# A change to a kernel

A Trainium2 kernel in Tile for eight cores. Each change is traced through the code before it is run; then its result is given, and at the end why.

## The inputs

From the reference program:

~~~python
kernel_name = 'mk_adj_preln_d4_adj_r2_86c03c'
~~~

The reference program's inputs, by name, type and shape, before any split over the cores:

~~~text
x: bfloat16 [4096, 64]
adj: bfloat16 [4096, 4096]
L0_gnn_t: bfloat16 [1]
L1_gnn_weight: bfloat16 [64, 64]
L2_gnn_W: bfloat16 [64, 64]
L2_gnn_b: bfloat16 [64]
L3_gnn_W_gat: bfloat16 [64, 64]
L3_gnn_a_gat: bfloat16 [128, 1]
L3_gnn_w_ih_e: bfloat16 [192, 128]
L3_gnn_w_hh_e: bfloat16 [192, 64]
L3_gnn_b_ih_e: bfloat16 [192]
L3_gnn_b_hh_e: bfloat16 [192]
L3_gnn_w_ih_n: bfloat16 [192, 64]
L3_gnn_w_hh_n: bfloat16 [192, 64]
L3_gnn_b_ih_n: bfloat16 [192]
L3_gnn_b_hh_n: bfloat16 [192]
~~~

## The kernel

This version passes the check below. Lines that stand in the diff are not repeated here, as marked.

~~~python
import concourse.bass as bass
from concourse import mybir
BF = mybir.dt.bfloat16
F32 = mybir.dt.float32
ALU = mybir.AluOpType
ACT = mybir.ActivationFunctionType
EPS = 1e-5
NEG = -9.0e15
ABSENT = 3.0e38
def input_shard_spec():
    ax = ("core_a", "core_b", "hbm")
    return {"adj": (ax, None), "x": (ax, None)}
def kernel(tc, ins, outs):
    nc = tc.nc
    V, S, G, T = nc.vector, nc.scalar, nc.gpsimd, nc.tensor
    adj, x, out = ins["adj"], ins["x"], outs[0]
    with (
        tc.sbuf_pool(name="sb", bufs=1) as sb,
        tc.psum_pool(name="ps", bufs=1) as pp,
    ):
        def bank(i, shape, dt=F32, name="pk"):
            return pp.tile(shape, dt, name=name, tag=f"bank{i}")
        h0g = sb.tile([128, 8, 256], BF, name="h0g")
        h1g = sb.tile([128, 8, 256], BF, name="h1g")
# ... lines 25 to 40 stand in the diff
    adj_v = adj[:, :].rearrange("(p m) c -> p m c", m=4)
    def load_chunk(i):
        hf, r = divmod(i, 8)
        return nc.sync.dma_start(out=nat[hf][:, r], in_=adj_v[:, 2 * hf : 2 * hf + 2, 512 * r : 512 * (r + 1)])
    w1 = sb.tile([128, 64], BF, name="w1")
    w2 = sb.tile([128, 64], BF, name="w2")
    b2 = sb.tile([128, 64], BF, name="b2")
    wg = sb.tile([128, 64], BF, name="wg")
    a12 = sb.tile([64, 2], BF, name="a12")
    wie = sb.tile([96, 2, 128], BF, name="wie")
    whe = sb.tile([96, 2, 64], BF, name="whe")
    win = sb.tile([96, 2, 64], BF, name="win")
# ... lines 53 to 221 stand in the diff
    rH = sb.tile([65, 2, 256], BF, name="rH")
# ... lines 223 to 285 stand in the diff
            T.matmul(acc[0:64, 128 * j : 128 * j + 128], lhsT=h3[:, m, :], rhs=dI[:, i, m, :], start=False, stop=False)
    def signed_product(b0, mats, i, name):
        acc = [bank(b0 + hf, [128, 256], name=f"{name}{hf}") for hf in range(2)]
        for hf in range(2):
            product(acc[hf], mats[hf], pieces(h3g, 0), True, False)
            diag_fix(acc[hf], i, hf)
# ... lines 292 to 312 stand in the diff
    G.tensor_scalar(out=cnt[:, :, 2], in0=cT[:], scalar1=-1.0, scalar2=4096.0, op0=ALU.mult, op1=ALU.add)
    has = sb.tile([128, 4, 3], F32, name="has")
    off = sb.tile([128, 4, 3], F32, name="off")
    ev3 = sb.tile([128, 4, 3], F32, name="ev3")
# ... lines 317 to 405 stand in the diff
~~~

## The check

Each version is built for the chip and then run in the instruction-level simulator with its race detector on. The run must end, and the outputs must be finite and agree with the reference within bounds. A version can fail by a data race, a semaphore race, a deadlock, NaN or inf, wrong values, a read of memory that it has not written, or a refusal by the build. The simulator fills memory that was never written with NaN and refuses most reads of bytes that still belong to an earlier tile. Tile gives a tile its slot at its first write; tiles of one tag take their slots in the order in which the code first writes them, while other ready work may be reordered; a deadlock over slots is found when the kernel is built.

## Change 1, to the kernel above

~~~diff
--- before.py
+++ after.py
@@ -25,16 +25,22 @@
         h2g = [sb.tile([128, 8, 128], BF, name=f"h2g{i}") for i in range(2)]
         h3g = [sb.tile([128, 8, 128], BF, name=f"h3g{i}") for i in range(2)]
         og = [sb.tile([128, 8, 128], BF, name=f"og{i}") for i in range(2)]
-        with tc.collective(
-            replica_groups=[list(range(8))],
-            shared_outs=[t[:] for t in (h0g, h1g, *h2g, *h3g, *og)],
-            sems=8,
-        ) as cc:
+        E = mybir.EngineType
+        with (
+            tc.collective(
+                replica_groups=[list(range(8))],
+                shared_outs=[t[:] for t in (h0g, h1g, *h2g, *h3g, *og)],
+                sems=8,
+            ) as cc,
+            tc.manual_schedule(engines={E.PE, E.DVE, E.Activation, E.Pool, E.SP}),
+        ):
             _body(nc, tc, V, S, G, T, sb, bank, cc, ins, adj, x, out, h0g, h1g, h2g, h3g, og)
 SYNC = mybir.DependencyInfo(mybir.DependencyClass.Sync, mybir.DependencyReason.DATA)
 AX = mybir.AxisListType.X
+EARLY = 8
+ON_ACT = (0, 1, 4, 7, 10, 13)
 def _body(nc, tc, V, S, G, T, sb, bank, cc, ins, adj, x, out, h0g, h1g, h2g, h3g, og):
-    pid = nc.sync.partition_id()
+    lo, hi = slice(0, 64), slice(64, 128)
     x0 = sb.tile([128, 4, 64], BF, name="x0")
     nc.sync.dma_start(out=x0[:], in_=x[:, :].rearrange("(p t) f -> p t f", p=128))
     nat = [sb.tile([128, 8, 2, 512], BF, name=f"nat{i}") for i in range(2)]
@@ -53,169 +59,221 @@
     whn = sb.tile([96, 2, 64], BF, name="whn")
     bia = sb.tile([65, 4, 192], BF, name="bia")
     dg = sb.tile([128, 4], BF, name="dg")
-    EARLY = 6
+    ident = sb.tile([128, 128], BF, name="ident")
+    eps = sb.tile([128, 1], F32, name="eps")
+    ones = sb.tile([128, 512], BF, name="ones")
+    onesf = sb.tile([128, 2], F32, name="onesf")
+    V.memset(ones[:], 1.0)
+    V.memset(eps[:], EPS)
+    V.memset(onesf[:, 0:1], 1.0)
+    V.memset(onesf[:, 1:2], 1.0 / 32)
+    G.memset(ident[:], 1.0)
+    G.affine_select(out=ident[:], in_=ident[:], compare_op=ALU.is_equal, fill=0.0, base=0, pattern=[[-1, 128]], channel_multiplier=1)
+    warm = bank(3, [128, 512], name="warm")
+    for i in range(8):
+        T.matmul(warm[:], lhsT=ones[:, 0:128], rhs=ones[:], start=True, stop=True)
     for c in range(EARLY):
         load_chunk(c)
-    lo, hi = slice(0, 64), slice(64, 128)
     for half in (lo, hi):
         nc.sync.dma_start(out=w1[half, :], in_=ins["L1_gnn_weight"][:, :])
-    late = [load_chunk(c) for c in range(EARLY, 16)]
-    for half in (lo, hi):
-        nc.sync.dma_start(out=w2[half, :], in_=ins["L2_gnn_W"][:, :])
-    nc.sync.dma_start(out=b2[:], in_=ins["L2_gnn_b"][:].partition_broadcast(128))
-    with nc.allow_non_contiguous_dma(reason="diagonal and column vectors"):
-        base = adj[:, :].flatten()[bass.ds(pid * 512, 511 * 4097 + 1)]
-        diag = bass.AP(base.tensor, base.offset, [[4 * 4097, 128], [4097, 4]], runtime_checks=base.runtime_checks)
-        nc.sync.dma_start(out=dg[:], in_=diag)
-        nc.sync.dma_start(out=a12[:], in_=ins["L3_gnn_a_gat"][:, :].rearrange("(i k) o -> k (i o)", i=2))
-    for half in (lo, hi):
-        nc.sync.dma_start(out=wg[half, :], in_=ins["L3_gnn_W_gat"][:, :])
-    for t, n in ((wie, "w_ih_e"), (whe, "w_hh_e"), (win, "w_ih_n"), (whn, "w_hh_n")):
-        nc.sync.dma_start(out=t[:], in_=ins["L3_gnn_" + n][:, :].rearrange("(g r) k -> r g k", r=96))
-    for i, n in enumerate(("b_ih_e", "b_hh_e", "b_ih_n", "b_hh_n")):
-        nc.sync.dma_start(out=bia[64:65, i, :], in_=ins["L3_gnn_" + n][:].unsqueeze(0))
-    ident = sb.tile([128, 128], BF, name="ident")
-    V.memset(ident[:], 1.0)
-    G.affine_select(out=ident[:], in_=ident[:], compare_op=ALU.is_equal, fill=0.0, base=0, pattern=[[-1, 128]], channel_multiplier=1)
-    eps = sb.tile([128, 1], F32, name="eps")
-    V.memset(eps[:], EPS)
-    ones = sb.tile([128, 128], BF, name="ones")
-    V.memset(ones[:], 1.0)
-    onesf = sb.tile([128, 1], F32, name="onesf")
-    V.memset(onesf[:], 1.0)
     xc = sb.tile([128, 4, 64], F32, name="xc")
     mu = sb.tile([128, 4], F32, name="mu")
     def rows(hf):
         return slice(2 * hf, 2 * hf + 2)
-    def norm_relu(tag, hf, dst):
-        sl = rows(hf)
-        junk = sb.tile([128, 2, 64], F32, name="junk" + tag)
-        ssq = sb.tile([128, 2], F32, name="ssq" + tag)
-        sd = sb.tile([128, 2], F32, name="sd" + tag)
-        rstd = sb.tile([128, 2], F32, name="rstd" + tag)
-        for j in range(2):
-            m = 2 * hf + j
-            V.scalar_tensor_tensor(out=junk[:, j, :], in0=xc[:, m, :], scalar=1.0, in1=xc[:, m, :], op0=ALU.mult, op1=ALU.mult, accum_out=ssq[:, j : j + 1])
-        S.activation(out=sd[:], in_=ssq[:], func=ACT.Sqrt, bias=eps[:], scale=1.0 / 64)
-        V.reciprocal(rstd[:], sd[:])
-        return V.scalar_tensor_tensor(out=dst, in0=xc[:, sl, :], scalar=0.0, in1=rstd[:].unsqueeze(2).to_broadcast([128, 2, 64]), op0=ALU.max, op1=ALU.mult)
-    def center(dst, src, total):
-        V.tensor_reduce(out=total, in_=src, axis=AX, op=ALU.add)
-        V.scalar_tensor_tensor(out=dst, in0=total.unsqueeze(2).to_broadcast([128, 2, 64]), scalar=-1.0 / 64, in1=src, op0=ALU.mult, op1=ALU.add)
+    class Norm:
+        def __init__(self, tag, hf):
+            self.hf = hf
+            self.junk = sb.tile([128, 2, 64], F32, name="junk" + tag)
+            self.ssq = sb.tile([128, 2], F32, name="ssq" + tag)
+            self.sd = sb.tile([128, 2], F32, name="sd" + tag)
+            self.rstd = sb.tile([128, 2], F32, name="rstd" + tag)
+        def square(self):
+            for j in range(2):
+                m = 2 * self.hf + j
+                V.scalar_tensor_tensor(out=self.junk[:, j, :], in0=xc[:, m, :], scalar=1.0, in1=xc[:, m, :], op0=ALU.mult, op1=ALU.mult, accum_out=self.ssq[:, j : j + 1])
+        def root(self):
+            S.activation(out=self.sd[:], in_=self.ssq[:], func=ACT.Sqrt, bias=eps[:], scale=1.0 / 64)
+        def scale(self, dst):
+            V.reciprocal(self.rstd[:], self.sd[:])
+            return V.scalar_tensor_tensor(out=dst[:, rows(self.hf), :], in0=xc[:, rows(self.hf), :], scalar=0.0, in1=self.rstd[:].unsqueeze(2).to_broadcast([128, 2, 64]), op0=ALU.max, op1=ALU.mult)
+    def total(dst, src):
+        V.tensor_reduce(out=dst, in_=src, axis=AX, op=ALU.add)
+    def center(dst, src, tot):
+        V.scalar_tensor_tensor(out=dst, in0=tot.unsqueeze(2).to_broadcast([128, 2, 64]), scalar=-1.0 / 64, in1=src, op0=ALU.mult, op1=ALU.add)
     def send(i, dst, src):
         inc = cc.remote_dma_broadcast_einops(dst, src, remote_sem=cc.sems[i], repeat="R p f -> S p R f")
         cc.wait_inc(cc.sems[i], inc, acquire=[dst])
-    h0 = sb.tile([128, 4, 64], BF, name="h0")
-    h1 = sb.tile([128, 4, 64], BF, name="h1")
-    xt = sb.tile([128, 4, 64], F32, name="xt")
-    t0 = sb.tile([128, 4], F32, name="t0")
-    t1 = sb.tile([128, 4], F32, name="t1")
-    for hf in range(2):
-        center(xc[:, rows(hf), :], x0[:, rows(hf), :], t0[:, rows(hf)])
-    for hf in range(2):
-        norm_relu(f"0{hf}", hf, h0[:, rows(hf), :])
-    for hf in range(2):
-        sl = rows(hf)
-        V.scalar_tensor_tensor(out=xt[:, sl, :], in0=h0[:, sl, :], scalar=-0.1, in1=xc[:, sl, :], op0=ALU.mult, op1=ALU.add)
-        center(xc[:, sl, :], xt[:, sl, :], t1[:, sl])
-    for hf in range(2):
-        last = norm_relu(f"1{hf}", hf, h1[:, rows(hf), :])
-    send(0, h1g[:], h1[:].rearrange("p a b -> p (a b)"))
-    tc.add_manual_dep(late[0].ins, last.ins.name, SYNC, reason="the first all-gather goes ahead of the rest of adj")
-    for a, b in zip(late[1:], late[:-1]):
-        tc.add_manual_dep(a.ins, b.ins.name, mybir.DependencyInfo(mybir.DependencyClass.NoSync, mybir.DependencyReason.DATA), reason="load order")
-    G.tensor_tensor(out=mu[:], in0=t0[:], in1=t1[:], op=ALU.add)
-    G.tensor_scalar(out=mu[:], in0=mu[:], scalar1=1.0 / 64, scalar2=None, op0=ALU.mult)
-    def tiles(hg, rs=range(8), ts=range(4)):
-        return [(r, t, hg[:].rearrange("p r (t f) -> p r t f", f=64)[:, r, t, :]) for r in rs for t in ts]
+    def flat(t, hf):
+        return t[:, rows(hf), :].rearrange("p a b -> p (a b)")
+    def tiles(hg, rs):
+        return [(r, t, hg[:, r, 64 * t : 64 * t + 64]) for r in rs for t in range(4)]
     def pieces(hg, pc):
         return [(r, 2 * pc + t2, hg[pc][:, r, 64 * t2 : 64 * t2 + 64]) for r in range(8) for t2 in range(2)]
     aT = [sb.tile([128, 8, 4, 256], BF, name=f"aT{i}") for i in range(2)]
     mP = [sb.tile([128, 8, 4, 256], BF, name=f"mP{i}") for i in range(2)]
+    low = sb.tile([128, 16], F32, name="low")
+    rneg = sb.tile([128, 1024], BF, name="rneg")
     def product(acc, mat, hs, first, last):
         n = len(hs)
         for i, (r, t, h) in enumerate(hs):
             g = i % 2
             T.matmul(acc[64 * g : 64 * g + 64, :], lhsT=h, rhs=mat[:, r, t, :], start=first and i < 2, stop=last and i >= n - 2)
+    pts = {}
+    def transpose(c):
+        hf, r = divmod(c, 8)
+        pt = pts[c] = bank(4 + c % 3, [128, 4, 2, 128], BF, name="pt")
+        for t in range(4):
+            for j in range(2):
+                T.transpose(pt[:, t, j, :], nat[hf][:, r, j, bass.ds(t, 128, step=4)], ident[:])
+    def evacuate(c):
+        hf, r = divmod(c, 8)
+        dst = aT[hf][:, r].rearrange("p t (m q) -> p t m q", m=2)
+        if c in ON_ACT:
+            S.copy(dst, pts[c][:])
+        else:
+            V.tensor_scalar(out=dst, in0=pts[c][:], scalar1=1.0, scalar2=3.4e38, op0=ALU.mult, op1=ALU.min, accum_out=low[:, c : c + 1])
+    def negatives(c):
+        hf, r = divmod(c, 8)
+        S.activation(out=rneg[:], in_=aT[hf][:, r].rearrange("p a b -> p (a b)"), func=ACT.Relu, scale=-1.0, accum_out=low[:, c : c + 1])
+    def mask(c, n=1):
+        hf, r = divmod(c, 8)
+        V.tensor_scalar(out=mP[hf][:, r : r + n], in0=aT[hf][:, r : r + n], scalar1=0.0, scalar2=None, op0=ALU.is_gt)
     def centered(w, name):
         wc = sb.tile([128, 65], BF, name=name)
         mn = sb.tile([128, 1], F32, name=name + "m")
         V.tensor_reduce(out=mn[:], in_=w[:], axis=AX, op=ALU.add)
-        G.tensor_scalar(out=mn[:], in0=mn[:], scalar1=1.0 / 64, scalar2=None, op0=ALU.mult)
-        G.tensor_scalar(out=wc[:, 0:64], in0=w[:], scalar1=mn[:], scalar2=None, op0=ALU.subtract)
-        G.tensor_copy(wc[:, 64:65], mn[:])
+        V.tensor_scalar(out=mn[:], in0=mn[:], scalar1=1.0 / 64, scalar2=None, op0=ALU.mult)
+        V.tensor_scalar(out=wc[:, 0:64], in0=w[:], scalar1=mn[:], scalar2=None, op0=ALU.subtract)
+        V.tensor_copy(wc[:, 64:65], mn[:])
         return wc
+    class Dense:
+        def __init__(self, tag, hf, yps, wc, dst):
+            self.hf, self.yps, self.wc, self.dst = hf, yps, wc, dst
+            self.ys = sb.tile([128, 256], BF, name="ys" + tag)
+            self.n = Norm(tag, hf)
+        def copy(self):
+            V.tensor_copy(self.ys[:], self.yps[:])
+        def multiply(self):
+            self.z = bank(7, [128, 2, 65], name="z")
+            for j in range(2):
+                T.matmul(self.z[:, j, :], lhsT=self.ys[:, 128 * j : 128 * j + 128], rhs=self.wc[:], start=True, stop=True)
+        def add(self):
+            sl = rows(self.hf)
+            V.tensor_tensor(out=xc[:, sl, :], in0=xc[:, sl, :], in1=self.z[:, :, 0:64], op=ALU.add)
+            self.n.square()
+            V.tensor_tensor(out=mu[:, sl], in0=mu[:, sl], in1=self.z[:, :, 64], op=ALU.add)
+        def finish(self):
+            self.n.root()
+            return self.n.scale(self.dst)
+    h0 = sb.tile([128, 4, 64], BF, name="h0")
+    h1 = sb.tile([128, 4, 64], BF, name="h1")
+    h2 = sb.tile([128, 4, 64], BF, name="h2")
+    h3 = sb.tile([128, 4, 64], BF, name="h3")
+    xt = sb.tile([128, 4, 64], F32, name="xt")
+    t0 = sb.tile([128, 4], F32, name="t0")
+    t1 = sb.tile([128, 4], F32, name="t1")
+    n0 = [Norm(f"0{hf}", hf) for hf in range(2)]
+    n1 = [Norm(f"1{hf}", hf) for hf in range(2)]
+    for hf in range(2):
+        total(t0[:, rows(hf)], x0[:, rows(hf), :])
+    for hf in range(2):
+        center(xc[:, rows(hf), :], x0[:, rows(hf), :], t0[:, rows(hf)])
+    for hf in range(2):
+        n0[hf].square()
+        n0[hf].root()
+    for hf in range(2):
+        sl = rows(hf)
+        n0[hf].scale(h0)
+        V.scalar_tensor_tensor(out=xt[:, sl, :], in0=h0[:, sl, :], scalar=-0.1, in1=xc[:, sl, :], op0=ALU.mult, op1=ALU.add)
+    for hf in range(2):
+        total(t1[:, rows(hf)], xt[:, rows(hf), :])
+    for hf in range(2):
+        center(xc[:, rows(hf), :], xt[:, rows(hf), :], t1[:, rows(hf)])
+    transpose(0)
+    evacuate(0)
+    for hf in range(2):
+        n1[hf].square()
+    for hf in range(2):
+        n1[hf].root()
+    for hf in range(2):
+        last = n1[hf].scale(h1)
+    send(0, h1g[:], h1[:].rearrange("p a b -> p (a b)"))
+    late = [load_chunk(c) for c in range(EARLY, 16)]
+    tc.add_manual_dep(late[0].ins, last.ins.name, SYNC, reason="the first all-gather goes ahead of the rest of adj")
+    for half in (lo, hi):
+        nc.sync.dma_start(out=w2[half, :], in_=ins["L2_gnn_W"][:, :])
+        nc.sync.dma_start(out=wg[half, :], in_=ins["L3_gnn_W_gat"][:, :])
+    nc.sync.dma_start(out=b2[:], in_=ins["L2_gnn_b"][:].partition_broadcast(128))
+    for t, n in ((wie, "w_ih_e"), (whe, "w_hh_e"), (win, "w_ih_n"), (whn, "w_hh_n")):
+        nc.sync.dma_start(out=t[:], in_=ins["L3_gnn_" + n][:, :].rearrange("(g r) k -> r g k", r=96))
+    for i, n in enumerate(("b_ih_e", "b_hh_e", "b_ih_n", "b_hh_n")):
+        nc.sync.dma_start(out=bia[64:65, i, :], in_=ins["L3_gnn_" + n][:].unsqueeze(0))
+    pid = nc.sync.partition_id()
+    with nc.allow_non_contiguous_dma(reason="diagonal and column vectors"):
+        nc.sync.dma_start(out=a12[:], in_=ins["L3_gnn_a_gat"][:, :].rearrange("(i k) o -> k (i o)", i=2))
+        base = adj[:, :].flatten()[bass.ds(pid * 512, 511 * 4097 + 1)]
+        diag = bass.AP(base.tensor, base.offset, [[4 * 4097, 128], [4097, 4]], runtime_checks=base.runtime_checks)
+        nc.sync.dma_start(out=dg[:], in_=diag)
+    y1 = [bank(hf, [128, 256], name=f"y1{hf}") for hf in range(2)]
+    transpose(1)
+    evacuate(1)
+    transpose(2)
+    evacuate(2)
+    transpose(3)
+    negatives(0)
+    evacuate(3)
+    transpose(4)
+    evacuate(4)
+    mask(0, 2)
+    transpose(5)
+    evacuate(5)
     w1c = centered(w1, "w1c")
-    def dense_half(tag, hf, yps, wc, hdst):
-        ys = sb.tile([128, 256], BF, name="ys" + tag)
-        V.tensor_copy(ys[:], yps[:])
-        z = bank(6 + hf, [128, 2, 65], name="z")
-        for j in range(2):
-            T.matmul(z[:, j, :], lhsT=ys[:, 128 * j : 128 * j + 128], rhs=wc[:], start=True, stop=True)
-        sl = rows(hf)
-        V.tensor_tensor(out=xc[:, sl, :], in0=xc[:, sl, :], in1=z[:, :, 0:64], op=ALU.add)
-        norm_relu(tag, hf, hdst)
-        V.tensor_tensor(out=mu[:, sl], in0=mu[:, sl], in1=z[:, :, 64], op=ALU.add)
-    h2 = sb.tile([128, 4, 64], BF, name="h2")
-    y1 = [bank(hf, [128, 256], name=f"y1{hf}") for hf in range(2)]
-    for hf in range(2):
-        for r in range(8):
-            pt = bank(4 + r % 2, [128, 4, 2, 128], BF, name="pt")
-            for t in range(4):
-                for j in range(2):
-                    T.transpose(pt[:, t, j, :], nat[hf][:, r, j, bass.ds(t, 128, step=4)], ident[:])
-            dst = aT[hf][:, r].rearrange("p t (m q) -> p t m q", m=2)
-            if r % 8 in (1, 3, 5):
-                S.copy(dst, pt[:])
-            else:
-                V.tensor_copy(dst, pt[:])
-        for r in range(8):
+    transpose(6)
+    negatives(1)
+    evacuate(6)
+    mask(2, 2)
+    transpose(7)
+    evacuate(7)
+    negatives(4)
+    d1 = [Dense(f"2{hf}", hf, y1[hf], w1c, h2) for hf in range(2)]
+    def step(c, prods, hf):
+        transpose(c)
+        evacuate(c)
+        for r in prods:
             product(y1[hf], aT[hf], tiles(h1g, [r]), r == 0, r == 7)
-        dense_half(f"2{hf}", hf, y1[hf], w1c, h2[:, rows(hf), :])
-        send(1 + hf, h2g[hf][:], h2[:, rows(hf), :].rearrange("p a b -> p (a b)"))
+    step(8, (0, 1, 2), 0)
+    step(9, (3, 4, 5), 0)
+    step(10, (6, 7), 0)
+    negatives(7)
+    d1[0].copy()
+    step(11, (0, 1), 1)
+    d1[0].multiply()
+    step(12, (2, 3), 1)
+    d1[0].add()
+    mask(4)
+    d1[0].finish()
+    send(1, h2g[0][:], flat(h2, 0))
+    send(7, h0g[:], h0[:].rearrange("p a b -> p (a b)"))
+    step(13, (4,), 1)
+    step(14, (5,), 1)
+    step(15, (6, 7), 1)
+    d1[1].copy()
+    d1[1].multiply()
+    d1[1].add()
     w2c = centered(w2, "w2c")
+    d1[1].finish()
+    send(2, h2g[1][:], flat(h2, 1))
+    y2 = [bank(2 + hf, [128, 256], name=f"y2{hf}") for hf in range(2)]
+    d2_ = [Dense(f"3{hf}", hf, y2[hf], w2c, h3) for hf in range(2)]
+    for hf in range(2):
+        product(y2[hf], aT[hf], pieces(h2g, 0), True, False)
+    negatives(10)
     bm = sb.tile([128, 1], F32, name="bm")
-    V.tensor_reduce(out=bm[:], in_=b2[:], axis=AX, op=ALU.add)
-    G.tensor_scalar(out=bm[:], in0=bm[:], scalar1=1.0 / 64, scalar2=None, op0=ALU.mult)
     bc = sb.tile([128, 64], F32, name="bc")
-    G.tensor_scalar(out=bc[:], in0=b2[:], scalar1=bm[:], scalar2=None, op0=ALU.subtract)
-    for hf in range(2):
-        G.tensor_tensor(out=xc[:, rows(hf), :], in0=xc[:, rows(hf), :], in1=bc[:].unsqueeze(1).to_broadcast([128, 2, 64]), op=ALU.add)
-    send(7, h0g[:], h0[:].rearrange("p a b -> p (a b)"))
-    h3 = sb.tile([128, 4, 64], BF, name="h3")
-    y2 = [bank(2 + hf, [128, 256], name=f"y2{hf}") for hf in range(2)]
-    for hf in range(2):
-        product(y2[hf], aT[hf], pieces(h2g, 0), True, False)
-    for hf in range(2):
-        product(y2[hf], aT[hf], pieces(h2g, 1), False, True)
-        dense_half(f"3{hf}", hf, y2[hf], w2c, h3[:, rows(hf), :])
-        send(3 + hf, h3g[hf][:], h3[:, rows(hf), :].rearrange("p a b -> p (a b)"))
-    sgn = sb.tile([128, 4, 512], BF, name="sgn")
-    cS = sb.tile([128, 4, 2], F32, name="cS")
-    for hf in range(2):
-        for j in range(2):
-            for q in range(2):
-                S.activation(out=sgn[:], in_=nat[hf][:, 4 * q : 4 * q + 4, j, :], func=ACT.Sign, accum_out=cS[:, 2 * hf + j, q : q + 1])
-    tP = sb.tile([128, 2, 4], F32, name="tP")
-    for hf in range(2):
-        for q in range(4):
-            V.tensor_scalar(out=mP[hf][:, 2 * q : 2 * q + 2], in0=aT[hf][:, 2 * q : 2 * q + 2], scalar1=0.0, scalar2=0.0, op0=ALU.is_gt, op1=ALU.add, accum_out=tP[:, hf, q : q + 1])
-    tot = sb.tile([128, 3], F32, name="tot")
-    V.tensor_reduce(out=tot[:, 0:1], in_=tP[:].rearrange("p a b -> p (a b)"), axis=AX, op=ALU.add)
-    V.tensor_reduce(out=tot[:, 1:2], in_=cS[:].rearrange("p a b -> p (a b)"), axis=AX, op=ALU.add)
-    V.tensor_tensor(out=tot[:, 2:3], in0=tot[:, 0:1], in1=tot[:, 1:2], op=ALU.subtract)
-    pf = bank(4, [1, 1], name="pf")
-    T.matmul(pf[:], lhsT=tot[:, 2:3], rhs=onesf[:], start=True, stop=True)
-    flag = sb.tile([1, 1], mybir.dt.int32, name="flag")
-    V.tensor_copy(flag[:], pf[:])
-    y0 = bank(5, [128, 4, 64], name="y0")
-    for m in range(4):
-        for i, (r, t, h) in enumerate(tiles(h0g)):
-            T.matmul(y0[:, m, :], lhsT=aT[m // 2][:, r, t, 128 * (m % 2) : 128 * (m % 2) + 128], rhs=h, start=i == 0, stop=i == 31)
-    s0 = sb.tile([128, 4], F32, name="s0")
-    junk0 = sb.tile([128, 4, 64], F32, name="junk0")
-    for m in range(4):
-        V.scalar_tensor_tensor(out=junk0[:, m, :], in0=y0[:, m, :], scalar=-0.01, in1=h0[:, m, :], op0=ALU.mult, op1=ALU.mult, accum_out=s0[:, m : m + 1])
+    total(bm[:], b2[:])
+    V.tensor_scalar(out=bm[:], in0=bm[:], scalar1=1.0 / 64, scalar2=None, op0=ALU.mult)
+    V.tensor_scalar(out=bc[:], in0=b2[:], scalar1=bm[:], scalar2=None, op0=ALU.subtract)
+    V.tensor_tensor(out=xc[:], in0=xc[:], in1=bc[:].unsqueeze(1).to_broadcast([128, 4, 64]), op=ALU.add)
     rP = sb.tile([128, 194], BF, name="rP")
     rM = sb.tile([128, 194], BF, name="rM")
     wcat = sb.tile([128, 192], BF, name="wcat")
@@ -223,63 +281,114 @@
     winT = sb.tile([64, 192], BF, name="winT")
     wgT = sb.tile([64, 128], BF, name="wgT")
     wid = sb.tile([96, 2, 2, 2, 64], BF, name="wid")
-    for d in range(2):
-        G.tensor_copy(wid[:, :, :, d, :], wie[:].rearrange("p g (i k) -> p g i k", i=2))
-    for i, rX in enumerate((rP, rM)):
-        ptw = bank(4, [128, 192], BF, name="ptw")
-        for g in range(2):
-            T.transpose(ptw[:, 96 * g : 96 * g + 96], wid[:, g, i].rearrange("p d k -> p (d k)"), ident[0:96, 0:96])
-        S.copy(rX[:, 0:192], ptw[:])
-    ptw = bank(4, [64, 192], BF, name="ptw2")
-    for g in range(2):
-        T.transpose(ptw[:, 96 * g : 96 * g + 96], win[:, g, :], ident[0:96, 0:96])
-    S.copy(winT[:], ptw[:])
-    ptw = bank(4, [64, 128], BF, name="ptw3")
-    T.transpose(ptw[:], wg[:], ident[:])
-    S.copy(wgT[:], ptw[:])
-    G.memset(rH[:], 0.0)
-    for i, w in enumerate((whe, whn)):
-        ptw = bank(4, [64, 192], BF, name="ptw4")
-        for g in range(2):
-            T.transpose(ptw[:, 96 * g : 96 * g + 96], w[:, g, :], ident[0:96, 0:96])
-        S.copy(rH[0:64, i, 0:128], ptw[:, 0:128])
-        S.mul(rH[0:64, i, 192:256], ptw[:, 128:192], 0.5)
+    G.memset(rH[:, :, 128:192], 0.0)
+    for i in range(2):
         G.tensor_tensor(out=rH[64:65, i, 0:128], in0=bia[64:65, 2 * i, 0:128], in1=bia[64:65, 2 * i + 1, 0:128], op=ALU.add)
         G.tensor_copy(rH[64:65, i, 128:192], bia[64:65, 2 * i, 128:192])
         G.tensor_scalar(out=rH[64:65, i, 192:256], in0=bia[64:65, 2 * i + 1, 128:192], scalar1=0.5, scalar2=None, op0=ALU.mult)
-    pw = bank(4, [128, 194], name="pw")
-    T.matmul(pw[:, 0:192], lhsT=wgT[:], rhs=winT[:], start=True, stop=True)
-    T.matmul(pw[:, 192:194], lhsT=wgT[:], rhs=a12[:], start=True, stop=True)
-    S.copy(wcat[:], pw[:, 0:192])
-    S.copy(rP[:, 192:194], pw[:, 192:194])
-    G.tensor_copy(rM[:, 192:193], rP[:, 193:194])
-    G.tensor_copy(rM[:, 193:194], rP[:, 192:193])
+    for d in range(2):
+        V.tensor_copy(wid[:, :, :, d, :], wie[:].rearrange("p g (i k) -> p g i k", i=2))
+    mask(5, 3)
+    pw1 = bank(4, [128, 2, 192], BF, name="pw1")
+    for i in range(2):
+        for g in range(2):
+            T.transpose(pw1[:, i, 96 * g : 96 * g + 96], wid[:, g, i].rearrange("p d k -> p (d k)"), ident[0:96, 0:96])
+    pw2 = bank(5, [64, 4, 192], BF, name="pw2")
+    for i, w in enumerate((win, whe, whn)):
+        for g in range(2):
+            T.transpose(pw2[:, i, 96 * g : 96 * g + 96], w[:, g, :], ident[0:96, 0:96])
+    T.transpose(pw2[:, 3, 0:128], wg[:], ident[:])
+    S.copy(winT[:], pw2[:, 0, :])
+    S.copy(wgT[:], pw2[:, 3, 0:128])
+    S.copy(rP[:, 0:192], pw1[:, 0, :])
+    S.copy(rM[:, 0:192], pw1[:, 1, :])
+    S.copy(rH[0:64, :, 0:128], pw2[:, 1:3, 0:128])
+    S.mul(rH[0:64, :, 192:256], pw2[:, 1:3, 128:192], 0.5)
+    negatives(13)
+    pc = [bank(b, [128, 512], name=f"pc{b}") for b in (6, 0)]
+    def count(hf, g0=0):
+        i = 0
+        for r in range(8):
+            for u in range(2):
+                g = i % 4
+                T.matmul(pc[hf][32 * g : 32 * g + 32, :], lhsT=ones[:, 0:32], rhs=mP[hf][:, r, 2 * u : 2 * u + 2, :].rearrange("p a b -> p (a b)"), start=i < 4, stop=i >= 12, tile_position=(0, 32 * g))
+                i += 1
+    count(0)
+    for hf in range(2):
+        product(y2[hf], aT[hf], pieces(h2g, 1), False, True)
+        d2_[hf].copy()
+        d2_[hf].multiply()
+    for hf in range(2):
+        d2_[hf].add()
+    for hf in range(2):
+        d2_[hf].finish()
+        send(3 + hf, h3g[hf][:], flat(h3, hf))
+    tiny = sb.tile([1, 1], F32, name="tiny")
+    S.activation(out=tiny[:], in_=eps[0:1, :], func=ACT.Tanh)
+    for r in (0, 2, 4, 6):
+        mask(8 + r, 2)
+    pw3 = bank(4, [128, 194], name="pw3")
+    T.matmul(pw3[:, 0:192], lhsT=wgT[:], rhs=winT[:], start=True, stop=True)
+    T.matmul(pw3[:, 192:194], lhsT=wgT[:], rhs=a12[:], start=True, stop=True)
+    S.copy(wcat[:], pw3[:, 0:192])
+    S.copy(rP[:, 192:194], pw3[:, 192:194])
+    S.copy(rM[:, 192:193], pw3[:, 193:194])
+    S.copy(rM[:, 193:194], pw3[:, 192:193])
+    fl = sb.tile([128, 3], F32, name="fl")
+    V.memset(fl[:], 0.0)
+    for c in range(16):
+        if c in ON_ACT:
+            V.tensor_scalar(out=low[:, c : c + 1], in0=low[:, c : c + 1], scalar1=-1.0, scalar2=None, op0=ALU.mult)
+    V.tensor_reduce(out=fl[:, 0:1], in_=low[:], axis=AX, op=ALU.min)
+    V.tensor_scalar(out=fl[:, 1:2], in0=fl[:, 0:1], scalar1=0.0, scalar2=None, op0=ALU.is_lt)
+    pf = bank(7, [1, 1], name="pf")
+    T.matmul(pf[:], lhsT=fl[:, 1:2], rhs=onesf[:, 0:1], start=True, stop=True)
+    flag = sb.tile([1, 1], mybir.dt.int32, name="flag")
+    V.tensor_copy(flag[:], pf[:])
     dgf = sb.tile([128, 4], F32, name="dgf")
+    dS = [sb.tile([128, 4], F32, name=f"dS{i}") for i in range(4)]
+    d2 = sb.tile([128, 4], F32, name="d2")
     G.tensor_copy(dgf[:], dg[:])
-    dS = [sb.tile([128, 4], F32, name=f"dS{i}") for i in range(4)]
     G.tensor_scalar(out=dS[0][:], in0=dgf[:], scalar1=0.0, scalar2=-1.0, op0=ALU.is_gt, op1=ALU.mult)
     G.tensor_scalar(out=dS[1][:], in0=dgf[:], scalar1=-1.0, scalar2=None, op0=ALU.mult)
     G.tensor_scalar(out=dS[2][:], in0=dgf[:], scalar1=0.0, scalar2=-1.0, op0=ALU.is_lt, op1=ALU.mult)
     G.tensor_scalar(out=dS[3][:], in0=dgf[:], scalar1=0.0, scalar2=-1.0, op0=ALU.min, op1=ALU.mult)
+    G.tensor_scalar(out=d2[:], in0=dgf[:], scalar1=0.5, scalar2=None, op0=ALU.mult)
     dI = sb.tile([128, 4, 4, 128], BF, name="dI")
-    for i in range(4):
+    def diag_matrix(i):
         for m in range(4):
-            G.tensor_scalar(out=dI[:, i, m, :], in0=ident[:], scalar1=dS[i][:, m : m + 1], scalar2=None, op0=ALU.mult)
-    G.tensor_tensor(out=mu[:], in0=mu[:], in1=s0[:], op=ALU.add)
-    G.tensor_scalar(out=mu[:], in0=mu[:], scalar1=bm[:], scalar2=1.0, op0=ALU.add, op1=ALU.add)
-    d2 = sb.tile([128, 4], F32, name="d2")
-    G.tensor_scalar(out=d2[:], in0=dgf[:], scalar1=0.5, scalar2=None, op0=ALU.mult)
-    xres = sb.tile([128, 4, 64], F32, name="xres")
-    d2h = sb.tile([128, 4, 64], F32, name="d2h")
-    G.tensor_tensor(out=xres[:], in0=xc[:], in1=mu[:].unsqueeze(2).to_broadcast([128, 4, 64]), op=ALU.add)
-    G.tensor_tensor(out=d2h[:], in0=h3[:], in1=d2[:].unsqueeze(2).to_broadcast([128, 4, 64]), op=ALU.mult)
-    G.tensor_tensor(out=xres[:], in0=xres[:], in1=d2h[:], op=ALU.add)
-    G.tensor_tensor(out=xres[:], in0=xres[:], in1=d2h[:], op=ALU.add)
+            V.tensor_scalar(out=dI[:, i, m, :], in0=ident[:], scalar1=dS[i][:, m : m + 1], scalar2=None, op0=ALU.mult)
+    for i in range(2):
+        diag_matrix(i)
     mtS = [sb.tile([128, 256], BF, name=f"mtS{i}") for i in range(2)]
     ntS = [sb.tile([128, 256], BF, name=f"ntS{i}") for i in range(2)]
     cN = sb.tile([128, 4], F32, name="cN")
     for t in (*mtS, *ntS, cN):
-        G.memset(t[:], 0.0)
+        V.memset(t[:], 0.0)
+    h3T = sb.tile([64, 512], BF, name="h3T")
+    pth = bank(5, [64, 512], BF, name="pth")
+    for m in range(4):
+        T.transpose(pth[:, 128 * m : 128 * m + 128], h3[:, m, :], ident[:])
+    S.copy(h3T[:], pth[:])
+    count(1)
+    cps = sb.tile([128, 2, 512], F32, name="cps")
+    for hf in range(2):
+        S.copy(cps[:, hf, :], pc[hf][:])
+    y0 = bank(5, [128, 4, 64], name="y0")
+    for m in range(4):
+        for i, (r, t, h) in enumerate(tiles(h0g, range(8))):
+            T.matmul(y0[:, m, :], lhsT=aT[m // 2][:, r, t, 128 * (m % 2) : 128 * (m % 2) + 128], rhs=h, start=i == 0, stop=i == 31)
+    s0 = sb.tile([128, 4], F32, name="s0")
+    junk0 = sb.tile([128, 4, 64], F32, name="junk0")
+    for m in range(4):
+        V.scalar_tensor_tensor(out=junk0[:, m, :], in0=y0[:, m, :], scalar=-0.01, in1=h0[:, m, :], op0=ALU.mult, op1=ALU.mult, accum_out=s0[:, m : m + 1])
+    pn = bank(7, [128, 4], name="pn")
+    for m in range(4):
+        for u in range(2):
+            o = 256 * u + 128 * (m % 2)
+            T.matmul(pn[:, m : m + 1], lhsT=cps[:, m // 2, o : o + 128], rhs=onesf[:, 1:2], start=u == 0, stop=u == 1)
+    cT = sb.tile([128, 4], F32, name="cT")
+    V.tensor_copy(cT[:], pn[:])
     def diag_fix(acc, i, hf):
         for j in range(2):
             m = 2 * hf + j
@@ -292,21 +401,19 @@
         for hf in range(2):
             product(acc[hf], mats[hf], pieces(h3g, 1), False, True)
         return acc
-    neg = nc.values_load(flag[:], min_val=0, max_val=1 << 22)
+    neg = nc.values_load(flag[:], min_val=0, max_val=128)
     mX = [sb.tile([128, 8, 4, 256], BF, name=f"mX{i}") for i in range(2)]
     with tc.If(neg > 0):
         for m in range(4):
             V.tensor_scalar(out=mX[0][:, 0:4].rearrange("p a b c -> p (a b c)").rearrange("p (a c) -> p a c", a=8), in0=nat[m // 2][:, :, m % 2, :], scalar1=0.0, scalar2=0.0, op0=ALU.is_lt, op1=ALU.add, accum_out=cN[:, m : m + 1])
         for op, i, dst, b0 in ((ALU.is_lt, 2, mtS, 0), (ALU.min, 3, ntS, 2)):
+            diag_matrix(i)
             for hf in range(2):
                 V.tensor_scalar(out=mX[hf][:], in0=aT[hf][:], scalar1=0.0, scalar2=None, op0=op)
             acc = signed_product(b0, mX, i, f"neg{i}")
             for hf in range(2):
                 V.tensor_copy(dst[hf][:], acc[hf][:])
     cnt = sb.tile([128, 4, 3], F32, name="cnt")
-    cT = sb.tile([128, 4], F32, name="cT")
-    G.tensor_tensor(out=cT[:], in0=cS[:, :, 0], in1=cS[:, :, 1], op=ALU.add)
-    G.tensor_tensor(out=cT[:], in0=cT[:], in1=cN[:], op=ALU.add)
     G.tensor_tensor(out=cnt[:, :, 0], in0=cT[:], in1=dS[0][:], op=ALU.add)
     G.tensor_tensor(out=cnt[:, :, 1], in0=cN[:], in1=dS[2][:], op=ALU.add)
     G.tensor_tensor(out=cT[:], in0=cnt[:, :, 0], in1=cnt[:, :, 1], op=ALU.add)
@@ -317,89 +424,134 @@
     G.tensor_scalar(out=has[:], in0=cnt[:], scalar1=0.0, scalar2=None, op0=ALU.is_gt)
     G.tensor_scalar(out=off[:], in0=has[:], scalar1=-1.0, scalar2=ABSENT, op0=ALU.add, op1=ALU.mult)
     G.memset(ev3[:], NEG)
-    h3T = sb.tile([64, 512], BF, name="h3T")
-    pth = bank(4, [64, 512], BF, name="pth")
-    for m in range(4):
-        T.transpose(pth[:, 128 * m : 128 * m + 128], h3[:, m, :], ident[:])
-    V.tensor_copy(h3T[:], pth[:])
+    xres = sb.tile([128, 4, 64], F32, name="xres")
+    d2h = sb.tile([128, 4, 64], F32, name="d2h")
+    G.tensor_tensor(out=d2h[:], in0=h3[:], in1=d2[:].unsqueeze(2).to_broadcast([128, 4, 64]), op=ALU.mult)
+    G.tensor_tensor(out=mu[:], in0=mu[:], in1=s0[:], op=ALU.add)
+    V.tensor_tensor(out=t0[:], in0=t0[:], in1=t1[:], op=ALU.add)
+    V.tensor_scalar(out=t0[:], in0=t0[:], scalar1=1.0 / 64, scalar2=1.0, op0=ALU.mult, op1=ALU.add)
+    G.tensor_tensor(out=mu[:], in0=mu[:], in1=t0[:], op=ALU.add)
+    G.tensor_scalar(out=mu[:], in0=mu[:], scalar1=bm[:], scalar2=None, op0=ALU.add)
+    G.tensor_tensor(out=xres[:], in0=xc[:], in1=mu[:].unsqueeze(2).to_broadcast([128, 4, 64]), op=ALU.add)
+    G.tensor_tensor(out=xres[:], in0=xres[:], in1=d2h[:], op=ALU.add)
+    G.tensor_tensor(out=xres[:], in0=xres[:], in1=d2h[:], op=ALU.add)
+    gE = [bank(4 + hf, [128, 2, 256], name=f"gE{hf}") for hf in range(2)]
+    gN = [bank(6 + hf, [128, 2, 256], name=f"gN{hf}") for hf in range(2)]
+    def open_gates(g, i, hf):
+        T.matmul(g[:], lhsT=ones[64:65, 0:128], rhs=rH[64:65, i, :].unsqueeze(1).to_broadcast([1, 2, 256]), start=True, stop=False)
+        for j in range(2):
+            m = 2 * hf + j
+            T.matmul(g[:, j, :], lhsT=h3T[:, 128 * m : 128 * m + 128], rhs=rH[0:64, i, :], start=False, stop=False)
     aP = signed_product(0, mP, 0, "aP")
     pS = [sb.tile([128, 256], BF, name=f"pS{hf}") for hf in range(2)]
     for hf in range(2):
         V.tensor_copy(pS[hf][:], aP[hf][:])
-    gE = [bank(4 + hf, [128, 2, 256], name=f"gE{hf}") for hf in range(2)]
-    gN = [bank(6 + hf, [128, 2, 256], name=f"gN{hf}") for hf in range(2)]
+    aA = [bank(2 + hf, [128, 256], name=f"aA{hf}") for hf in range(2)]
+    product(aA[0], aT[0], pieces(h3g, 0), True, False)
+    diag_fix(aA[0], 1, 0)
     pe = bank(0, [128, 4, 2], name="pe")
-    def bias(g, i):
-        T.matmul(g[:], lhsT=ones[64:65, :], rhs=rH[64:65, i, :].unsqueeze(1).to_broadcast([1, 2, 256]), start=True, stop=False)
-    for hf in range(2):
-        bias(gE[hf], 0)
-        bias(gN[hf], 1)
+    for hf in range(2):
         for j in range(2):
             m = 2 * hf + j
             q = slice(128 * j, 128 * j + 128)
-            lh = h3T[:, 128 * m : 128 * m + 128]
-            T.matmul(gE[hf][:, j, :], lhsT=lh, rhs=rH[0:64, 0, :], start=False, stop=False)
+            T.matmul(pe[:, m, :], lhsT=pS[hf][:, q], rhs=rP[:, 192:194], start=True, stop=False)
+            T.matmul(pe[:, m, :], lhsT=mtS[hf][:, q], rhs=rM[:, 192:194], start=False, stop=True)
+    for hf in range(2):
+        open_gates(gE[hf], 0, hf)
+        open_gates(gN[hf], 1, hf)
+        for j in range(2):
+            q = slice(128 * j, 128 * j + 128)
             T.matmul(gE[hf][:, j, 0:192], lhsT=pS[hf][:, q], rhs=rP[:, 0:192], start=False, stop=False)
             T.matmul(gE[hf][:, j, 0:192], lhsT=mtS[hf][:, q], rhs=rM[:, 0:192], start=False, stop=j == 1)
-            T.matmul(pe[:, m, :], lhsT=pS[hf][:, q], rhs=rP[:, 192:194], start=True, stop=False)
-            T.matmul(pe[:, m, :], lhsT=mtS[hf][:, q], rhs=rM[:, 192:194], start=False, stop=True)
+    product(aA[1], aT[1], pieces(h3g, 0), True, False)
+    diag_fix(aA[1], 1, 1)
+    product(aA[0], aT[0], pieces(h3g, 1), False, True)
+    class Cell:
+        def __init__(self, g, hf, acc, tag, eng):
+            self.g, self.sl, self.acc, self.eng = g, rows(hf), acc, eng
+            self.tr, self.tz, self.nn, self.za, self.zb = (sb.tile([128, 2, 64], F32, name=n + tag) for n in ("tr", "tz", "nn", "za", "zb"))
+        def gates(self):
+            S.activation(out=self.tr[:], in_=self.g[:, :, 0:64], func=ACT.Tanh, scale=0.5)
+            S.activation(out=self.tz[:], in_=self.g[:, :, 64:128], func=ACT.Tanh, scale=0.5)
+        def new1(self):
+            V.scalar_tensor_tensor(out=self.nn[:], in0=self.tr[:], scalar=1.0, in1=self.g[:, :, 192:256], op0=ALU.add, op1=ALU.mult)
+        def new2(self):
+            V.tensor_tensor(out=self.nn[:], in0=self.nn[:], in1=self.g[:, :, 128:192], op=ALU.add)
+        def new3(self):
+            S.activation(out=self.nn[:], in_=self.nn[:], func=ACT.Tanh)
+        def mix(self):
+            e = self.eng
+            e.tensor_scalar(out=self.za[:], in0=self.tz[:], scalar1=1.0, scalar2=None, op0=ALU.subtract)
+            e.tensor_tensor(out=self.za[:], in0=self.za[:], in1=d2[:, self.sl].unsqueeze(2).to_broadcast([128, 2, 64]), op=ALU.mult)
+            e.tensor_tensor(out=self.zb[:], in0=self.tz[:], in1=d2h[:, self.sl, :], op=ALU.mult)
+            e.tensor_tensor(out=self.zb[:], in0=self.zb[:], in1=xres[:, self.sl, :], op=ALU.add)
+        def mix_dve(self):
+            V.scalar_tensor_tensor(out=self.za[:], in0=self.tz[:], scalar=1.0, in1=d2[:, self.sl].unsqueeze(2).to_broadcast([128, 2, 64]), op0=ALU.subtract, op1=ALU.mult)
+            V.tensor_tensor(out=self.zb[:], in0=self.tz[:], in1=d2h[:, self.sl, :], op=ALU.mult)
+            V.tensor_tensor(out=self.zb[:], in0=self.zb[:], in1=xres[:, self.sl, :], op=ALU.add)
+        def final(self):
+            e = self.eng
+            e.tensor_tensor(out=self.nn[:], in0=self.nn[:], in1=self.za[:], op=ALU.mult)
+            e.tensor_tensor(out=self.acc, in0=self.zb[:], in1=self.nn[:], op=ALU.subtract)
+    ob = sb.tile([128, 4, 64], BF, name="ob")
+    ce = [Cell(gE[hf], hf, xres[:, rows(hf), :], f"e{hf}", G) for hf in range(2)]
+    cn = [Cell(gN[hf], hf, ob[:, rows(hf), :], f"n{hf}", V) for hf in range(2)]
     esb = sb.tile([128, 4, 2], F32, name="esb")
+    mx = sb.tile([128, 4], F32, name="mx")
     V.tensor_copy(esb[:], pe[:])
     V.scalar_tensor_tensor(out=ev3[:, :, 0:2], in0=esb[:], scalar=0.2, in1=esb[:], op0=ALU.mult, op1=ALU.max)
     V.tensor_tensor(out=ev3[:], in0=ev3[:], in1=has[:], op=ALU.mult)
     V.tensor_tensor(out=ev3[:], in0=ev3[:], in1=off[:], op=ALU.add)
-    mx = sb.tile([128, 4], F32, name="mx")
     V.tensor_reduce(out=mx[:], in_=ev3[:], axis=AX, op=ALU.max)
     V.tensor_tensor(out=ev3[:], in0=ev3[:], in1=mx[:].unsqueeze(2).to_broadcast([128, 4, 3]), op=ALU.subtract)
     S.activation(out=ev3[:], in_=ev3[:], func=ACT.Exp)
+    ce[0].gates()
+    ce[1].gates()
     zz = sb.tile([128, 4, 3], F32, name="zz")
+    zs = sb.tile([128, 4], F32, name="zs")
+    pq = sb.tile([128, 4, 2], F32, name="pq")
     V.tensor_tensor(out=zz[:], in0=ev3[:], in1=cnt[:], op=ALU.mult)
-    zs = sb.tile([128, 4], F32, name="zs")
     V.tensor_reduce(out=zs[:], in_=zz[:], axis=AX, op=ALU.add)
     V.reciprocal(zs[:], zs[:])
-    pq = sb.tile([128, 4, 2], F32, name="pq")
     V.tensor_tensor(out=pq[:], in0=ev3[:, :, 0:2], in1=zs[:].unsqueeze(2).to_broadcast([128, 4, 2]), op=ALU.mult)
-    V.tensor_tensor(out=pq[:, :, 1], in0=pq[:, :, 1], in1=pq[:, :, 0], op=ALU.subtract)
     pd = sb.tile([128, 2, 4, 128], BF, name="pd")
     pB = sb.tile([128, 2, 512], F32, name="pB")
-    for i in range(2):
-        pb = bank(i, [128, 512], name=f"pb{i}")
+    pb = [bank(i, [128, 512], name=f"pb{i}") for i in range(2)]
+    def spread(i):
         for m in range(4):
             V.tensor_scalar(out=pd[:, i, m, :], in0=ident[:], scalar1=pq[:, m, i : i + 1], scalar2=None, op0=ALU.mult)
-            T.matmul(pb[:, 128 * m : 128 * m + 128], lhsT=ones[:], rhs=pd[:, i, m, :], start=True, stop=True)
-        S.copy(pB[:, i, :], pb[:])
-    aA = signed_product(2, aT, 1, "aA")
+        T.matmul(pb[i][:], lhsT=ones[:, 0:128], rhs=pd[:, i].rearrange("p a b -> p (a b)"), start=True, stop=True)
+    product(aA[1], aT[1], pieces(h3g, 1)[:8], False, False)
+    spread(0)
+    S.copy(pB[:, 0, :], pb[0][:])
+    product(aA[1], aT[1], pieces(h3g, 1)[8:], False, True)
+    V.tensor_tensor(out=pq[:, :, 1], in0=pq[:, :, 1], in1=pq[:, :, 0], op=ALU.subtract)
+    spread(1)
+    S.copy(pB[:, 1, :], pb[1][:])
+    for hf in range(2):
+        ce[hf].new1()
+        ce[hf].new2()
+        ce[hf].new3()
+    for hf in range(2):
+        ce[hf].mix()
+        ce[hf].final()
+    uS = [sb.tile([128, 256], BF, name=f"uS{hf}") for hf in range(2)]
     for hf in range(2):
         V.tensor_tensor(out=ntS[hf][:], in0=ntS[hf][:], in1=pB[:, 1, 256 * hf : 256 * hf + 256], op=ALU.mult)
+        V.tensor_tensor(out=uS[hf][:], in0=aA[hf][:], in1=pB[:, 0, 256 * hf : 256 * hf + 256], op=ALU.mult)
         for j in range(2):
-            m = 2 * hf + j
-            T.matmul(gN[hf][:, j, :], lhsT=h3T[:, 128 * m : 128 * m + 128], rhs=rH[0:64, 1, :], start=False, stop=False)
-            T.matmul(gN[hf][:, j, 0:192], lhsT=ntS[hf][:, 128 * j : 128 * j + 128], rhs=wcat[:], start=False, stop=False)
-    ob = sb.tile([128, 4, 64], BF, name="ob")
-    def cell(g, hf, acc, tag):
-        sl = rows(hf)
-        tr = sb.tile([128, 2, 64], F32, name="tr" + tag)
-        tz = sb.tile([128, 2, 64], F32, name="tz" + tag)
-        nn = sb.tile([128, 2, 64], F32, name="nn" + tag)
-        za = sb.tile([128, 2, 64], F32, name="za" + tag)
-        zb = sb.tile([128, 2, 64], F32, name="zb" + tag)
-        S.activation(out=tr[:], in_=g[:, :, 0:64], func=ACT.Tanh, scale=0.5)
-        S.activation(out=tz[:], in_=g[:, :, 64:128], func=ACT.Tanh, scale=0.5)
-        V.scalar_tensor_tensor(out=nn[:], in0=tr[:], scalar=1.0, in1=g[:, :, 192:256], op0=ALU.add, op1=ALU.mult)
-        V.tensor_tensor(out=nn[:], in0=nn[:], in1=g[:, :, 128:192], op=ALU.add)
-        S.activation(out=nn[:], in_=nn[:], func=ACT.Tanh)
-        V.scalar_tensor_tensor(out=za[:], in0=tz[:], scalar=1.0, in1=d2[:, sl].unsqueeze(2).to_broadcast([128, 2, 64]), op0=ALU.subtract, op1=ALU.mult)
-        V.tensor_tensor(out=zb[:], in0=tz[:], in1=d2h[:, sl, :], op=ALU.mult)
-        V.tensor_tensor(out=zb[:], in0=zb[:], in1=xres[:, sl, :], op=ALU.add)
-        V.tensor_tensor(out=nn[:], in0=nn[:], in1=za[:], op=ALU.mult)
-        V.tensor_tensor(out=acc, in0=zb[:], in1=nn[:], op=ALU.subtract)
-    for hf in range(2):
-        cell(gE[hf], hf, xres[:, rows(hf), :], f"e{hf}")
-    for hf in range(2):
-        uS = sb.tile([128, 256], BF, name=f"uS{hf}")
-        V.tensor_tensor(out=uS[:], in0=aA[hf][:], in1=pB[:, 0, 256 * hf : 256 * hf + 256], op=ALU.mult)
+            q = slice(128 * j, 128 * j + 128)
+            T.matmul(gN[hf][:, j, 0:192], lhsT=ntS[hf][:, q], rhs=wcat[:], start=False, stop=False)
         for j in range(2):
-            T.matmul(gN[hf][:, j, 0:192], lhsT=uS[:, 128 * j : 128 * j + 128], rhs=wcat[:], start=False, stop=j == 1)
-        cell(gN[hf], hf, ob[:, rows(hf), :], f"n{hf}")
-        send(5 + hf, og[hf][:], ob[:, rows(hf), :].rearrange("p a b -> p (a b)"))
+            q = slice(128 * j, 128 * j + 128)
+            T.matmul(gN[hf][:, j, 0:192], lhsT=uS[hf][:, q], rhs=wcat[:], start=False, stop=j == 1)
+    for hf in range(2):
+        c = cn[hf]
+        c.gates()
+        c.new1()
+        c.new2()
+        c.new3()
+        c.mix_dve()
+        c.final()
+        send(5 + hf, og[hf][:], flat(ob, hf))
         nc.sync.dma_start(out=out[:, :].rearrange("(r p u t) f -> u p r (t f)", r=8, p=128, u=2)[hf], in_=og[hf][:])
~~~

### Trace

1. The diff in order.
- Hunk 1: wraps the body in `tc.manual_schedule` for five engines; moves `EARLY` out, now 8; adds `ON_ACT`; moves `pid` and `lo, hi`.
- Hunk 2, first part: moves the constants up, widens `ones` to 512 columns and `onesf` to 2, adds `warm` in bank3, and splits `norm_relu` into class `Norm`.
- Hunk 2, middle: `transpose`/`evacuate` over bank4 to bank6, minima in `low`, masks `mP` made early, class `Dense` with `z` in bank7, and `mu` no longer set from `t0` and `t1`.
- Hunk 2, last part: sends, late loads, `y1` in banks 0 and 1, `y2` in banks 2 and 3, bias added to `xc`.
- Hunk 3: `pw1`, `pw2`, `pw3`, counting by matmul into `pc` (banks 6 and 0), `pf` and `pn` in bank7, `pth` and `y0` in bank5, `dI` in parts.
- Hunk 4: `neg` limit 128, `diag_matrix(i)` inside the If, old `cT` sums removed.
- Hunk 5: `mu` and `xres` assembled late, gates in banks 4 to 7, `aA` in banks 2 and 3, `pb` in banks 0 and 1, class `Cell`.

2. Can the transpose ring stall under a fixed order? `bank(4 + c % 3, ...)` gives c=0 bank4, c=1 bank5, c=2 bank6, c=3 bank4. Before `transpose(3)` the code has already written `evacuate(0)`. A middle trip, c=8, takes bank6, last held by c=5, evacuated earlier. The last, c=15, takes bank4 after c=12. One `pt` is 4·2·128·2 = 2048 bytes, one bank. Each new tile waits only on an evacuation earlier in the code, so the ring moves.

3. Does `z` in bank7 close a cycle in the second dense layer? The code runs `product(y2[hf]...)`, `copy`, `multiply` for hf=0 and hf=1, and only then both `add`s. TensorE order: product 0, multiply 0, product 1, multiply 1. VectorE order: copy 0, copy 1, add 0, add 1. Multiply 1 waits for add 0 to free bank7. Add 0 sits behind copy 1, which needs product 1, and product 1 stands before multiply 1. The chain has an end, so there is no cycle per engine. The first layer has `d1[0].add()` before `d1[1].multiply()`, which is simpler still.

4. Are the other bank reuses in order? Bank6: `pt` 14, then `pc[0]`, read into `cps`, then `gN[0]`. Bank0: `y1[0]`, `pc[1]`, the negative product, `aP[0]`, `pe`, `pb[0]`; `S.copy(cps...)`, `V.tensor_copy(pS...)` and `V.tensor_copy(esb[:], pe[:])` each come before the next writer. Bank5: `pt`, `pw2`, `pth`, `y0`, `gE[1]`; `S.copy(h3T[:], pth[:])` precedes `y0`. Bank3: `warm` is read by nobody and `y2[1]` follows. Nothing blocks here.

5. Is `low` fully written before its reduction? VectorE fills column c for c outside `ON_ACT` through `accum_out`. For 0, 1, 4, 7, 10 and 13 there are `negatives(0)`, `(1)`, `(4)`, `(7)`, `(10)`, `(13)`, each after its `evacuate`. All 16 columns exist. The ACT columns hold a sum of relu(-x) and are negated, so the minimum is below 0 exactly when a negative entry exists.

6. Is `mP` complete for `count`? `mask(0, 2)`, `mask(2, 2)`, `mask(4)`, `mask(5, 3)` cover 0 to 7 before `count(0)`. The loop over 0, 2, 4, 6 covers 8 to 15 before `count(1)`. In `count`, i=0 to 3 start the four 32-partition groups, i=7 adds to g=3, and i=12 to 15 stop. The PSUM page of the Trainium skill has `first_mm` clear only the quadrants that the matmul writes, so the four groups in one bank do not clear each other. `pn` sums 128 partitions times 1/32: each group's rows are 32 copies, so the count is right, and `cT` replaces the sign sum properly.

7. `rH`: zeros in columns 128:192, ScalarE in 0:128 and 192:256 for rows 0 to 63, GpSimd for row 64. Every column is covered. `pw2` is 4·192·2 = 1536 bytes.

8. Who writes `mu` before its first read? The old code set it with `G.tensor_tensor(out=mu[:], in0=t0[:], in1=t1[:], op=ALU.add)`, then scaled it by 1/64, ahead of the dense layers. Both lines are removed. The new code has `mu = sb.tile([128, 4], F32, name="mu")`, and the next line naming it is in `Dense.add`: `V.tensor_tensor(out=mu[:, sl], in0=mu[:, sl], in1=self.z[:, :, 64], op=ALU.add)`. Could a memset stand between? The memsets ahead of this read are on `ones`, `eps`, `onesf` and `ident`; `fl`, `mtS`, `ntS`, `cN`, `rH` and `ev3` come later. None names `mu`. Line gaps 25 to 40, 53 to 221 and 223 to 285 are stated to stand in the diff, so no hidden line sits between the tile and this read.

9. Following it by hand: the first trip is `d1[0].add()` with `sl` = 0:2. It reads `mu[:, 0:2]`, eight bytes per partition, as `in0`; nothing has written them. The instruction's own output is the tile's first write. `d1[1].add()` does likewise for columns 2:4. `d2_` then adds onto the result.

10. Could the late assembly replace the value? `V.tensor_tensor(out=t0[:], in0=t0[:], in1=t1[:], op=ALU.add)` and the scaling carry the old t0 and t1 contribution, but `G.tensor_tensor(out=mu[:], in0=mu[:], in1=t0[:], op=ALU.add)` adds it onto `mu`. It is not an assignment. The unwritten content therefore stays in `mu`, passes into `xres` through `in1=mu[:].unsqueeze(2)`, and into `ob` and the output. The late addition assumes that `mu` began at zero, and no line makes it so.

11. Remaining places, briefly. `dI` for i=2 and 3 is built inside the If, before its own `signed_product`; i=0 and 1 are built outside. In `Cell`, GpSimd takes only `mix` and `final`, whose operands `tz`, `d2`, `d2h`, `xres`, `nn` lie in SBUF; PSUM gates are read by ScalarE and VectorE, with one PSUM input each. `aA[1]` is stopped only by its second slice `[8:]`. The sends' internals are not printed; nothing shown in their order closes a loop.

12. Weighing: the only fault found is the read of `mu` in the first `Dense.add`, certain on every schedule, since no writer exists. Its first sign is a read of memory never written. Should that read be let through, the simulator's NaN fill would carry into the output, so NaN is the second candidate. No build refusal or slot cycle was found ahead of it. The forecast is a failure by reading unwritten memory.

Verdict before the run: it reads memory that it has not written, or goes out of bounds (chance of passing: 3 in 100).

### Result

The version read memory that it had not written, or went out of bounds.

~~~text
concourse.bass_interp.WorkerFailure: Worker process crashed during simulation: 1 (exit code 1), 2 (exit code 1), 3 (exit code 1), 4 (exit code 1), 5 (exit code 1), 6 (exit code 1), 7 (exit code 1), 8 (exit code 1)
Worker 1 raised RuntimeError: Attempt to read data for sbuf tensor mu_158 (id: 33) accessed memory that's uninitialized
(The other workers' errors are in this exception's `raised`, and on stderr.)
~~~

## Trying a fix

Steps 8 to 10 found this: `mu_158` is the `[128, 4]` tile `mu`, first read in `Dense.add`. As its late assembly adds rather than assigns, the repair must supply zeros. A VectorE memset beside the declaration precedes both slices' first additions and changes none of the later terms.

~~~diff
--- before.py
+++ after.py
@@ -79,4 +79,5 @@
     xc = sb.tile([128, 4, 64], F32, name="xc")
     mu = sb.tile([128, 4], F32, name="mu")
+    V.memset(mu[:], 0.0)
     def rows(hf):
         return slice(2 * hf, 2 * hf + 2)
~~~

The memset writes all four columns before the VectorE additions, so both halves start at zero. The later sum of `t0` and `t1`, scaled by 1/64, still enters once, with 1.0 and `bm` added once. No tile is added and PSUM is untouched. The remaining risk is a fault later in the long rewrite, such as a race or wrong gate values, that the early crash hid; none was found in the printed lines. Chance of passing: 84 in 100.

The patched version passed the check.

The pass confirms that the missing zeros were the only fault the check could find on this input; the patched version was not run on a chip. The memset cures the fault: the late addition now gives the right sum. It adds one VectorE instruction and takes back no part of the change. Zeros are not the only repair, though the try says that the repair must supply them: by the code, writing (`t0` + `t1`) / 64 + 1.0 into `mu` before the first `add`, without the late addition, would also do.

## Why change 1 failed

The rule comes from the check's text: a version can fail by a read of memory that it has not written. It decides the case because an accumulation reads its own output tile. Before the change, `G.tensor_tensor(out=mu[:], in0=t0[:], in1=t1[:], op=ALU.add)` wrote all of `mu` without reading it, ahead of the dense layers.

By the code a chip would be harmed too (not run): whatever bytes lay in that slot would be added into `mu`, then into `xres`, `ob` and the output.

The trace in hindsight. Steps 8 to 10 decided it: the removed initialiser, the first reader, and the late line that accumulates. They hold.

Step 11 left the sends' internals open. The patched version, with every hunk of the change kept, passed, which settles the bank order and the sends for the simulator only, on the paths that ran; a deadlock over slots was already ruled out when the kernel was built. The trace's second candidate, NaN, is the same fault, and the patched version's outputs were finite.

To carry over. When a change removes or defers the first write of a tile, check that every byte of it is still written before its first read; an accumulation that takes the tile as an input counts as a read.
